# A change to a kernel

A Trainium2 kernel in Tile. Each change is traced through the code before it is run; then its result is given, and at the end why.

## The inputs

From the reference program:

~~~python
kernel_name = 'mk_conv_preact_d4_conv_nchw128_3db239'
~~~

The reference program's inputs, by name, type and shape:

~~~text
x: float32 [4, 128, 128, 128]
L0_conv_offset_w: float32 [27, 128, 3, 3]
L0_conv_offset_b: float32 [27]
L0_conv_weight: float32 [128, 128, 3, 3]
L1_conv_w3: float32 [16, 128, 5, 7]
L1_conv_w4: float32 [16, 16]
L1_conv_w5: float32 [128, 16]
L2_conv_pre_w: float32 [128]
L2_conv_pre_b: float32 [128]
L2_conv_post_w: float32 [128]
L2_conv_post_b: float32 [128]
L2_conv_dw_w: float32 [64, 1, 3, 3]
L2_conv_in_proj_w: float32 [256, 64]
L2_conv_conv_w: float32 [128, 1, 3, 3]
L2_conv_conv_b: float32 [128]
L2_conv_x_proj_w: float32 [4, 36, 128]
L2_conv_dt_w: float32 [4, 128, 4]
L2_conv_dt_b: float32 [4, 128]
L2_conv_A_logs: float32 [512, 16]
L2_conv_Ds: float32 [512]
L2_conv_out_norm_w: float32 [128]
L2_conv_out_norm_b: float32 [128]
L2_conv_out_proj_w: float32 [64, 128]
L3_conv_W: float32 [128, 128, 3, 3]
L3_conv_b: float32 [128]
~~~

## The kernel

This version passes the check below. Parts that the changes do not touch are left out, as marked.

~~~python
from contextlib import ExitStack
import numpy as np
import concourse.bass as bass
import concourse.tile as tile
from concourse import mybir
from concourse.masks import make_identity
from concourse._compat import with_exitstack
F32 = mybir.dt.float32
I32 = mybir.dt.int32
U32 = mybir.dt.uint32
AF = mybir.ActivationFunctionType
ALU = mybir.AluOpType
PSUM = bass.MemoryType.PSUM
DRAM = bass.MemoryType.DRAM
P = 128
H = 128
W = 128
HW = H * W
R = 4
N = R * W
NBLK = H // R
KK = 9
NST = 16
NDIR = 4
DTR = 4
HALF = P // 2
Q = 32
NG = 4
# ... lines 29 to 35 left out
ROWS = 16
BPS = ROWS // R
SB = 8
# ... lines 39 to 55 left out
def keep_order(tc, started):
    last = {}
    for ins in tc.nc.cur_bb.bb.instructions[started:]:
        before = last.get(ins.engine)
        if before is not None:
            tc.add_manual_dep(
                ins,
                before,
# ... lines 64 to 66 left out
        last[ins.engine] = ins.name
MORE = None
def weave(n, order, ready=lambda t: True):
    total = n + max(step[0] for group in order for step in group if step is not MORE)
    for t in range(total):
        while not ready(t):
            yield None
        left = iter(())
        for k, group in enumerate(order):
            for step in group:
                if step is MORE:
                    next(left, None)
                elif 0 <= t - step[0] < n:
                    more = step[1](t - step[0])
                    left = left if more is None else more
            yield (t + (k + 1) / len(order)) / total
        for _ in left:
            pass
@with_exitstack
def conv_preact_kernel(ctx: ExitStack, tc: tile.TileContext, a: dict, nb: int):
    nc = tc.nc
    x_in, out = a["x"], a["out"]
    const = ctx.enter_context(tc.tile_pool(name="const", bufs=1))
    small = ctx.enter_context(tc.tile_pool(name="small", bufs=2))
    dram = ctx.enter_context(tc.tile_pool(name="dram", bufs=2, space=DRAM))
    pss = ctx.enter_context(tc.tile_pool(name="scps", bufs=1, space=PSUM))
    psb = ctx.enter_context(tc.tile_pool(name="bgps", bufs=1, space=PSUM))
    def load(pool, src, shape, name, **kw):
        t = pool.tile(shape, F32, name=name, **kw)
        nc.sync.dma_start(t, src)
        return t
    def bank(which, name):
        return psb.tile([P, N], F32, name=name, tag=f"bank{which}")
    waiting = []
    beside = {}
    def store(dst, src, after=3, of=None):
        waiting.append([after, of, dst, src])
    def stored(of):
        return all(w[1] is not of for w in waiting)
    def tick():
        for w in waiting:
            w[0] -= 1
        due = [w for w in waiting if w[0] <= 0]
        waiting[:] = [w for w in waiting if w[0] > 0]
        for w in due:
            nc.sync.dma_start(*w[2:])
    def flush():
        while waiting:
            nc.sync.dma_start(*waiting.pop(0)[2:])
    ident = const.tile([P, P], F32, name="ident")
    make_identity(nc, ident)
    less = const.tile([P, P], F32, name="less")
    nc.vector.tensor_scalar_mul(less, ident, -1.0)
    started = len(tc.nc.cur_bb.bb.instructions)
    nc.scalar.preload_act_table_set(LOG_EXP)
# ... lines 122 to 128 stand in the diff
        return vec[:, i : i + 1]
    def eps_col(value, name):
        t = const.tile([P, 1], F32, name=name)
        nc.vector.memset(t, value)
        return t
    gn_eps = eps_col(GN_EPS, "gn_eps")
    pre_eps = eps_col(PRE_EPS, "pre_eps")
    out_eps = eps_col(OUT_EPS, "out_eps")
    minus = eps_col(-1.0, "minus")
    zero = const.tile([P, 2 * P], F32, name="zero")
    nc.vector.memset(zero, 0.0)
    wd = const.tile([P, NDIR, P], F32, name="wd")
    with ExitStack() as s:
        temp = s.enter_context(tc.tile_pool(name="temp", bufs=1))
        xdt = load(temp, a["xdt"], [DTR, NDIR, P], "xdt_sb")
        dtt = load(temp, a["dtt"], [DTR, NDIR, P], "dtt_sb")
        for k in range(NDIR):
            pw = bank(0, "pwd")
            nc.tensor.matmul(pw[:, 0:P], xdt[:, k, :], dtt[:, k, :], start=True, stop=True)
            nc.scalar.copy(wd[:, k, :], pw[:, 0:P])
    neg_a = load(const, a["alog"], [P, NDIR, NST], "neg_a")
    nc.scalar.activation(neg_a, neg_a, AF.Exp)
    nc.vector.tensor_scalar_mul(neg_a, neg_a, -1.0)
    ds = const.tile([P, 1], F32, name="ds")
    nc.vector.reduce_sum(ds, vec[:, V_DS : V_DS + NDIR], axis=mybir.AxisListType.X)
    def blk(t, i):
        return t[:, i * N : (i + 1) * N]
    def rows_of(t, y, n):
        return t[:, y * W : (y + n) * W].rearrange("p (r w) -> p r w", w=W)
    def flat(t):
        return t.rearrange("p r w -> p (r w)")
    def rsqrt(dst, src, eps):
        nc.scalar.activation(dst, src, AF.Ln, bias=eps)
        nc.scalar.activation(dst, dst, AF.Exp, scale=-0.5)
    def gn_affine(stats, which=0):
        both = bank(which, "pmv")
        mv = small.tile([P, 2], F32, name="mv")
        nc.vector.bn_aggr(mv, stats)
        pm = both[:, 0:1]
        nc.tensor.matmul(pm, gmat, mv[:, 0:1], start=True, stop=True)
        d = small.tile([P, 1], F32, name="gnd")
        nc.vector.tensor_sub(d, mv[:, 0:1], pm)
        e = small.tile([P, 1], F32, name="gne")
        nc.vector.scalar_tensor_tensor(e, d, d, mv[:, 1:2], ALU.mult, ALU.add)
# ... lines 173 to 177 left out
        nc.vector.scalar_tensor_tensor(sh, pm, -1.0, sc, ALU.mult, ALU.mult)
# ... lines 179 to 181 left out
    def image(name, parts=P):
        return dram.tile([parts, HW], F32, name=name)
    def layer0_table(st, spare=True):
        xb = x_in[st["b"]].rearrange("c h w -> c (h w)")
# ... lines 186 to 190 left out
        with ExitStack() as s:
            lp = s.enter_context(tc.tile_pool(name="l0l", bufs=2, side="right"))
            got = {}
            def fetch(j):
                got[j] = load(lp, xb[:, 2 * j * N : 2 * (j + 1) * N], [P, 2 * N], "xst", bufs=3)
            def measure(j):
                for i in range(2):
                    nc.vector.bn_stats(stats[:, 2 * j + i, :], blk(got[j], i))
# ... lines 199 to 209 left out
            def fetch_block(i):
                got["x", i] = load(lp, blk(xb, i), [P, N], "xt", bufs=4)
            def normalise(i):
                got["n", i] = xn = lp.tile([P, N], F32, name="xn", bufs=3)
                nc.scalar.activation(xn, got["x", i], AF.Identity, bias=sh, scale=sc)
                store(blk(xnd, i), xn)
            def turn(i):
                got["t", i] = pt = bank(2, "pt") if spare else pss.tile([P, N], F32, name="pt", tag="pa", bufs=2)
                for r in range(R):
                    nc.tensor.transpose(
                        pt[:, r * P : (r + 1) * P], got["n", i][:, r * W : (r + 1) * W], ident
                    )
            def put(i):
                y = i * R
                gt = lp.tile([P, R, P], F32, name="gt", bufs=4)
                nc.scalar.copy(gt, got["t", i])
# ... lines 226 to 235 left out
    def layer0(st):
        while "table" not in st:
            yield None
        xb = x_in[st["b"]].rearrange("c h w -> c (h w)")
        table, xnd = st["table"], st["xn"]
        keep, stats_out = image("x1d"), new_stats(st["b"], 1)
        with ExitStack() as s:
            wp = s.enter_context(tc.tile_pool(name="l0w", bufs=1))
            ow = load(wp, a["ow"], [P, KK, Q], "ow_sb")
            ob = load(wp, a["ob"].partition_broadcast(P), [P, Q], "ob_sb")
# ... lines 246 to 248 left out
            pp = s.enter_context(tc.tile_pool(name="l0p", bufs=2))
# ... lines 250 to 270 left out
            def fetch_strip(j):
                y0 = j * ROWS
                top, end = max(0, y0 - 1), min(H, y0 + ROWS + 1)
                xs = pp.tile([P, ROWS + 2, W], F32, name="xs", bufs=1)
                nc.sync.dma_start(xs[:, 0 : end - top, :], rows_of(xnd, top, end - top))
# ... lines 276 to 278 left out
            def positions(j):
# ... lines 280 to 284 left out
                for t, ty, tx in taps():
                    for q in range(BPS):
                        rs = row_span(y0 + q * R, ty, top)
                        if rs is not None:
                            (ro, rf), (co, cf) = rs, span(tx, W)
                            jobs[q].append((po3[q * Q : (q + 1) * Q, ro, co], ow[:, t, :], xs[:, rf, cf]))
                for n in range(KK):
                    for q in range(BPS):
                        if n < len(jobs[q]):
                            dst, wt, src = jobs[q][n]
                            nc.tensor.matmul(dst, wt, src, start=n == 0, stop=n == len(jobs[q]) - 1)
                    yield
                pos_c = mp.tile([P, N], F32, name="pos_c")
                nc.scalar.copy(pos_c, po)
                yield
                pt = bank(3, "ptp")
                for r in range(R):
                    nc.tensor.transpose(pt[:, r * P : (r + 1) * P], pos_c[:, r * W : (r + 1) * W], ident)
                yield
                off = mp.tile([P, ROWS, Q], F32, name="off")
                nc.vector.tensor_tensor(
                    off,
                    pt.rearrange("p (n c) -> p n c", c=Q),
                    ob.unsqueeze(1).to_broadcast([P, ROWS, Q]),
# ... lines 309 to 311 left out
                nc.scalar.activation(mask, off[:, :, 18:27], AF.Exp, scale=-1.0)
                yield
                got_axis = []
                for axis in range(2):
                    pos = mp.tile([P, ROWS, KK], F32, name=f"pos{axis}")
                    nc.vector.tensor_scalar(
                        pos, off[:, :, axis:18:2], -MAX_OFF, MAX_OFF, ALU.max, ALU.min
                    )
                    base = ybase if axis == 0 else xbase.unsqueeze(1).to_broadcast([P, ROWS, KK])
                    nc.vector.tensor_tensor(pos, pos, base, ALU.add)
                    got_axis.append((yield from floor_weights(pos.rearrange("p r k -> p (r k)"), axis)))
# ... lines 323 to 330 left out
                nc.vector.scalar_tensor_tensor(hy, hy, float(TW), hx, ALU.mult, ALU.add)
# ... lines 332 to 338 left out
            def where(n):
                i, k = divmod(n, KK)
                return i, k, i // BPS, i % BPS
            def gather(n):
                i, k, j, q = where(n)
                if k == 0:
                    got["x", i] = load(pp, blk(xb, i), [P, N], "xres", bufs=2)
                idx = got["i", j][1]
                got["g", n] = g = gp.tile([P, R, 4, P], F32, name="g")
                for r in range(R):
                    m = (r * BPS + q) * KK + k
                    nc.gpsimd.indirect_dma_start(
# ... lines 351 to 353 left out
                        in_offset=bass.IndirectOffsetOnAxis(ap=idx[:, m : m + 1], axis=0),
                    )
            def weigh_low(c):
                def one(n):
# ... lines 358 to 361 left out
                    for r in range(R):
                        nc.scalar.activation(
                            pw[:, r * P : (r + 1) * P] if c == 0 else g[:, r, c, :],
                            g[:, r, c, :], AF.Copy, scale=wv[:, r, q, k, c : c + 1],
                        )
                return one
            def weigh(n):
# ... lines 369 to 373 left out
                for r in range(R):
                    nc.vector.scalar_tensor_tensor(
                        v[:, r, :], g[:, r, 3, :], wv[:, r, q, k, 3:4], pw[:, r, :], ALU.mult, ALU.add
                    )
            def turn(n):
                v, g = got.pop(("v", n)), got.pop(("g", n))
                got["t", n] = pst = bank(1, "pst")
                for r in range(R):
                    dst = pst[:, r * P : (r + 1) * P]
                    nc.tensor.matmul(dst, g[:, r, 2, :], ident, start=True, stop=False)
                    nc.tensor.matmul(dst, v[:, r, :], ident, start=False, stop=True)
            def copy(n):
                got["c", n] = smp = pp.tile([P, N], F32, name="smp")
                nc.scalar.copy(smp, got.pop(("t", n)))
# ... lines 388 to 392 left out
            def add(n):
# ... lines 394 to 399 left out
                store(blk(keep, i), x1)
            per, strips = BPS * KK, H // ROWS
            ahead = {}
            def look(n):
                j, m = divmod(n, per)
# ... lines 405 to 407 left out
                if m > 1:
                    next(ahead.get(j + 1, iter(())), None)
                if m == per - 1:
                    for _ in ahead.get(j + 1, ()):
# ... lines 412 to 417 left out
            for n, _ in enumerate(positions(0)):
                yield share * min(1.0, (n + 1) / 21)
            order = [[(2, weigh_low(1)), (3, turn)], [(5, add), (0, gather), (2, weigh_low(2))],
                     [(2, weigh_low(0))], [(3, copy), (0, look)], [(2, weigh), (4, project)]]
# ... lines 422 to 427 left out
    def layer1(st):
# ... lines 429 to 431 left out
        with ExitStack() as s:
            wp = s.enter_context(tc.tile_pool(name="l1w", bufs=1))
            pp = s.enter_context(tc.tile_pool(name="l1p", bufs=2))
# ... lines 435 to 440 left out
            nc.scalar.copy(w54, pw[0:M, 0:P])
# ... lines 442 to 451 left out
            def fetch(i):
                if i % BPB == 0:
                    top, end = strip(i)
                    got["x", i // BPB] = xr = pp.tile([P, SB + 8, W], F32, name="xr")
                    nc.sync.dma_start(xr[:, 0 : end - top, :], rows_of(x1d, top, end - top))
            def normalise(i):
                j = i // BPB
                top, end = strip(i)
                if i % BPB == 0:
                    got["n", j] = pp.tile([P, SB + 8, W], F32, name="xn1", bufs=3)
                half = (end - top + 1) // 2
                o = slice(0, half) if i % BPB == 0 else slice(half, end - top)
                for y in range(o.start, o.stop, R):
                    sl = slice(y, min(y + R, o.stop))
                    nc.scalar.activation(
                        got["n", j][:, sl, :], got["x", j][:, sl, :], AF.Identity, bias=sh, scale=sc
                    )
            def rows_in(i):
# ... lines 470 to 472 left out
                use = [x for x in use if x[1] is not None]
                for n, (ky, (o, f)) in enumerate(use):
# ... lines 475 to 478 left out
            def copy(i):
                j, q = divmod(i, BPB)
                if q == 0:
                    got["t", j] = pp.tile([M, SB, W], F32, name="t")
                nc.scalar.copy(got["t", j][:, q * R : (q + 1) * R, :], got.pop(("p", i)))
            def move(i):
                j, q = divmod(i, BPB)
# ... lines 486 to 490 left out
            def fetch_block(i):
                got["r", i] = load(pp, blk(x1d, i), [P, N], "xr1", bufs=4)
            def columns_in(i):
                j, q = divmod(i, BPB)
# ... lines 495 to 498 left out
            def add(i):
# ... lines 500 to 502 left out
                store(blk(keep, i), x2)
            order = [[(0, fetch), (5, copy)], [(4, rows_in), MORE], [MORE], [(9, add)], [MORE],
# ... lines 505 to 508 left out
    def layer2_pre(st):
# ... lines 510 to 515 left out
        with ExitStack() as s:
            wp = s.enter_context(tc.tile_pool(name="l2w", bufs=1))
            pp = s.enter_context(tc.tile_pool(name="l2p", bufs=2))
# ... lines 519 to 527 left out
            for t in range(6):
                nc.vector.tensor_mul(convw[:, t, :], convw[:, t, :], inx)
                half = slice(t // 3 * HALF, (t // 3 + 1) * HALF)
                nc.vector.tensor_scalar_mul(diag[:, t % 3, half], eye2, dww[:, t : t + 1])
# ... lines 532 to 536 left out
            pb = bank(0, "pb0")[:, 0:1]
            nc.tensor.matmul(pb, cmat, sh, start=True, stop=True)
            shc = wp.tile([P, 1], F32, name="shc")
            nc.scalar.copy(shc, pb)
            yield 0.0
            got = {}
            def fetch(i):
                got["x", i] = load(pp, blk(x2d, i), [P, N], "xr2", bufs=3)
            def centre(i):
                got["d", i] = pd = bank(2, "pd2")
                nc.tensor.matmul(pd, cms, got.pop(("x", i)), start=True, stop=True)
            def square(i):
                pd = got.pop(("d", i))
                got["d", i] = d = pp.tile([P, N], F32, name="d2", bufs=3)
                nc.scalar.activation(d, pd, AF.Identity, bias=shc)
                got["s", i] = sq = pp.tile([P, N], F32, name="sq2", bufs=3)
                nc.scalar.activation(sq, pd, AF.Square, bias=shc)
# ... lines 554 to 558 left out
            def scale(i):
# ... lines 560 to 571 left out
            def affine(to_block):
                to = {0: slice(1, R + 1), -1: slice(R + 1, R + 2), 1: slice(0, 1)}[to_block]
                of = {0: slice(0, R), -1: slice(0, 1), 1: slice(R - 1, R)}[to_block]
                def one(i):
# ... lines 576 to 578 left out
                    for t, part in zip(window(i + to_block), (slice(HALF, P), low)):
                        nc.scalar.activation(
                            t[part, to, :], d[part, of, :], AF.Identity,
                            bias=vec[part, V_PREB : V_PREB + 1], scale=vec[part, V_PREW : V_PREW + 1],
# ... lines 583 to 588 left out
            def convolve(i):
# ... lines 590 to 597 left out
                for n, (t, ty, tx) in enumerate(use):
# ... lines 599 to 606 left out
            def copy(i):
                j, q = divmod(i, BPB)
                if q == 0:
                    got["us", j] = pp.tile([P, SB, W], F32, name="u2")
                    got["zs", j] = pp.tile([P, SB, W], F32, name="z2")
                sl = slice(q * R, (q + 1) * R)
                nc.scalar.activation(
                    flat(got["us", j][:, sl, :]), got.pop(("u", i)), AF.Identity, bias=col(V_CONVB)
                )
                yt = pp.tile([P, N], F32, name="yt")
                nc.scalar.copy(yt, got.pop(("y", i)))
                store(blk(yd, i)[low], yt[low])
                out = W if i == 0 else 0
                store(yd[HALF:P, i * N - W + out : (i + 1) * N - W], yt[HALF:P, out:])
# ... lines 621 to 623 left out
            def finish_strip(i):
                j, q = divmod(i, BPB)
                z = got["zs", j]
                nc.scalar.copy(flat(z[:, q * R : (q + 1) * R, :]), got.pop(("z", i)))
                if q < BPB - 1:
                    return
                u = got.pop(("us", j))
# ... lines 631 to 633 left out
                if "decays" in beside:
                    beside["decays"]()
# ... lines 636 to 644 left out
                o = y0 % CH
                nc.vector.tensor_copy(got["c"][:, :, o : o + SB].rearrange("p w h -> p h w"), u)
                if (y0 + SB) % CH == 0:
                    c0 = y0 + SB - CH
                    for q in range(4):
                        part = slice(q * W // 4, (q + 1) * W // 4)
                        store(
                            ucol.rearrange("p (w h) -> p w h", h=H)[:, part, c0 : c0 + CH],
                            got["c"][:, part, :], 3 + 3 * q,
                        )
            order = [[(6, convolve), (0, fetch), (2, centre)], [MORE], [MORE], [MORE], [(2, square)],
                     [MORE], [MORE], [(3, spread_variance)], [MORE], [MORE], [(3, invert)], [MORE],
                     [MORE], [(4, affine(-1))], [MORE], [(4, affine(0)), MORE], [(3, scale)], [(5, shift)],
                     [(4, affine(1)), MORE], [(6, copy)], [(6, gate)], [], [(6, finish_strip), MORE], [MORE], [MORE]]
            yield from weave(NBLK, order)
            flush()
        st["out"] = NBLK + 1
    def scan(pull):
        hp = ctx.enter_context(tc.tile_pool(name="sch", bufs=5, side="right"))
        bp = ctx.enter_context(tc.tile_pool(name="scb", bufs=2, side="right"))
        sp = ctx.enter_context(tc.tile_pool(name="scp", bufs=2, side="right"))
        seq = []
        for st in sts:
            for k in (0, 1, 3, 2):
                back = k >= 2
                order = reversed(range(NBLK)) if back else range(NBLK)
                seq += [(st, k, i, back) for i in order]
        carries = {}
        blocks = [{} for _ in seq] + [None]
        ahead = {"turn": -1, "made": 0}
        def decays(at):
            beside["decays"] = lambda: decays(at + 1)
            while ahead["made"] < min(at + 2, len(seq) * NST):
                decay(ahead["made"])
                ahead["made"] += 1
        def fetch(t):
            if t < len(seq):
                st, k, i, _ = seq[t]
                while st.get("out", 0) < (i + 1 if k == 0 else NBLK + 1):
                    pull()
                    tick()
                if "y" not in st:
                    st["y"] = image("yrow"), image("ycol")
# ... lines 688 to 695 stand in the diff
                carries[st["b"], k] = carry = small.tile([P, NST], F32, name="carry")
                nc.vector.memset(carry, 0.0)
            c["carry"] = carries[st["b"], k]
            u = c["u"]
            pdt = pss.tile([P, N], F32, name="pdt", tag="dub")
            nc.tensor.matmul(pdt, wd[:, k, :], u, start=True, stop=True)
            yield
# ... lines 703 to 711 stand in the diff
            one_e = sp.tile([P, N], F32, name="one_e", bufs=1)
            nc.scalar.activation(one_e, e, AF.Identity, bias=1.0)
            yield
            px = pss.tile([P, N], F32, name="pxbc", tag="dub")
            nc.tensor.matmul(px, xbc[:, k, :], u, start=True, stop=True)
            ln = sp.tile([P, N], F32, name="ln", bufs=1)
# ... lines 718 to 790 stand in the diff
        def finish(t):
            st, k, i, back = seq[t]
            y = sp.tile([P, N], F32, name="y", bufs=1)
            nc.scalar.copy(y, blocks[t]["y"])
# ... lines 795 to 812 stand in the diff
            for _ in prepare(t):
                for _ in range(3):
                    pull()
# ... lines 816 to 904 stand in the diff
        CH = 16
        BPC = CH // R
        keep, stats_out = image("x3d"), new_stats(st["b"], 3)
        yrow, ycol = st["y"]
        urow = st["u"][0]
        with ExitStack() as s:
            wp = s.enter_context(tc.tile_pool(name="l2tw", bufs=1))
            lp = s.enter_context(tc.tile_pool(name="l2tl", bufs=3))
            pp = s.enter_context(tc.tile_pool(name="l2tp", bufs=2))
            outt = load(wp, a["outt"], [P, P], "outt_sb")
            event = load(wp, a["event"], [P, P], "event_sb")
            cmd = wp.tile([P, P], F32, name="cmd")
            nc.vector.tensor_scalar_mul(cmd, cmat, ds)
            po = bank(0, "po0")
            nc.tensor.matmul(po[:, 0:P], outt, cmat, start=True, stop=True)
            owc = wp.tile([P, P], F32, name="owc")
            nc.scalar.copy(owc, po[:, 0:P])
            pe = bank(1, "pe0")
            nc.tensor.matmul(pe[:, 0:P], event, cmat, start=True, stop=True)
            evc = wp.tile([P, P], F32, name="evc")
            nc.scalar.copy(evc, pe[:, 0:P])
            got = {}
            def fetch_columns(n):
                y, q = (NBLK - 1 - n) * R // CH * CH, n % BPC
                if q == 0:
                    got["c", y] = lp.tile([P, W, CH], F32, name="ycols", bufs=2)
                part = slice(q * W // BPC, (q + 1) * W // BPC)
                nc.sync.dma_start(
                    got["c", y][:, part, :], ycol.rearrange("p (w h) -> p w h", h=H)[:, part, y : y + CH]
                )
            def fetch(i):
                got["in", i] = (
                    got["c", i * R // CH * CH],
                    load(lp, blk(yrow, i), [P, N], "yrl"),
                    load(lp, blk(urow, i), [P, N], "url"),
                )
            def fetch_gate(i):
                got["z", i] = load(lp, blk(st["z"], i), [P, N], "zl", bufs=5)
                got["y", i] = load(lp, blk(st["y1"], i), [P, N], "yl", bufs=5)
            def fetch_skip(i):
                got["x", i] = load(lp, blk(st["x2"], i), [P, N], "xl", bufs=4)
            def centre(i):
                cols, yr, ur = got.pop(("in", i))
                got["p", i] = pd = bank(0, "pd3")
                nc.tensor.matmul(pd, cmat, yr, start=True, stop=False)
                nc.tensor.matmul(pd, cmd, ur, start=False, stop=False)
                o = i * R % CH
                nc.tensor.matmul(
                    pd.rearrange("p (r w) -> p r w", w=W), cmat,
                    cols[:, :, o : o + R].rearrange("p w h -> p h w"), start=False, stop=True,
                )
            def square(i):
                p = got["p", i]
                got["d", i] = d = pp.tile([P, N], F32, name="d3", bufs=3)
                if engine is nc.gpsimd:
                    nc.scalar.copy(d, p)
# ... lines 961 to 968 left out
            def whiten(i):
                engine.tensor_mul(got["d", i], got.pop(("p", i)), got.pop(("s", i)))
            def colour(i):
                d = got["d", i]
                nc.scalar.activation(d, d, AF.Identity, bias=col(V_ONB), scale=col(V_ONW))
# ... lines 974 to 980 left out
            def square_out(i):
                p = got["q", i]
                got["e", i] = d = pp.tile([P, N], F32, name="d4", bufs=4)
                if engine is nc.gpsimd:
                    nc.scalar.copy(d, p)
# ... lines 986 to 993 left out
            def scale(i):
                engine.tensor_mul(got["e", i], got.pop(("q", i)), got.pop(("t", i)))
            def affine(i):
                d = got["e", i]
                nc.scalar.activation(d, d, AF.Identity, bias=col(V_POSTB), scale=col(V_POSTW))
# ... lines 999 to 1002 left out
            def measure(i):
                d = got.pop(("o", i))
                nc.vector.bn_stats(stats_out[:, i, :], d)
                store(blk(keep, i), d)
            def r(what):
                return lambda n: what(NBLK - 1 - n)
            def ready(n):
                return st["summed"] > min(max(n - 2, -1), NBLK - 1) and stored(st["y"])
            order = [[(2, r(fetch)), (3, r(fetch_gate)), (7, r(fetch_skip))], [(4, r(centre)), (6, r(gated))],
                     [(5, r(spread_variance))], [(9, r(affine))], [(0, fetch_columns), (10, r(measure))],
                     [(4, r(square)), (5, r(invert))], [], [(7, r(spread_out))], [(5, r(whiten)), (9, r(add))],
                     [(6, r(project))], [(7, r(invert_out))], [(5, r(colour))], [(8, r(scale))], [],
                     [(6, r(square_out))], []]
            if engine is nc.vector:
                order = [[(4, r(centre)), (2, r(fetch)), (3, r(fetch_gate)), (4, r(fetch_skip))],
                         [(6, r(scale))], [(0, fetch_columns), (7, r(measure))], [(4, r(square)), (6, r(affine))],
# ... lines 1019 to 1021 left out
            yield from weave(NBLK, order, ready)
            flush()
        st["x3"], st["stats3"] = keep, stats_out
    def layer3(st):
        x3d, stats = st["x3"], st["stats3"]
        ob = out[st["b"]].rearrange("c h w -> c (h w)")
        with ExitStack() as s:
            wp = s.enter_context(tc.tile_pool(name="l3w", bufs=1))
            pp = s.enter_context(tc.tile_pool(name="l3p", bufs=2))
# ... lines 1031 to 1041 left out
            def fetch(i):
                if i % BPB == 0:
                    top, end = strip(i)
                    got["x", i // BPB] = xr = pp.tile([P, SB + 2, W], F32, name="xr3", bufs=4)
                    nc.sync.dma_start(xr[:, 0 : end - top, :], rows_of(x3d, top, end - top))
            def normalise(i):
                j = i // BPB
                top, end = strip(i)
                if i % BPB == 0:
                    got["n", j] = pp.tile([P, SB + 2, W], F32, name="xn3", bufs=3)
                half = (end - top + 1) // 2
                o = slice(0, half) if i % BPB == 0 else slice(half, end - top)
                nc.scalar.activation(
                    got["n", j][:, o, :], got["x", j][:, o, :], AF.Identity, bias=sh, scale=sc
                )
            def convolve(i):
# ... lines 1058 to 1061 left out
                for t, ty, tx in taps():
                    rs = row_span(y, ty, top)
                    if rs is not None:
                        (ro, rf), (co, cf) = rs, span(tx, W)
                        jobs.append((p[:, ro, co], w[:, t, :], xn[:, rf, cf]))
                at = slice(y - top, y - top + R)
                for x in (0, W - 1):
                    jobs.append((p[:, :, x : x + 1], edge, xn[:, at, x : x + 1]))
# ... lines 1070 to 1072 left out
                for n, (dst, wt, src) in enumerate(jobs):
                    nc.tensor.matmul(dst, wt, src, start=n == 0, stop=n == len(jobs) - 1)
                    yield
            def add(i):
                y, top = i * R, strip(i)[0]
                o = pp.tile([P, N], F32, name="o")
                at = slice(y - top, y - top + R)
                nc.vector.scalar_tensor_tensor(
                    o, flat(got.pop(("p", i))), col(V_B3), flat(got["x", i // BPB][:, at, :]), ALU.add, ALU.add
                )
                store(blk(ob, i), o)
# ... lines 1084 to 1087 left out
    def chain(parts):
        total = sum(w for _, w in parts)
        done = 0.0
        for stage, w in parts:
            for f in stage:
                yield None if f is None else (done + w * f) / total
            done += w
    def abreast(one, other):
        at, then = 0.0, 0.0
        for at in one:
            yield 0.5 * (at + then)
            while then < min(1.0, 1.05 * at):
                then = next(other, 1.0)
                yield 0.5 * (at + then)
# ... lines 1102 to 1112 left out
    def together(main, side, share):
        at = 0.0
        def pull():
            nonlocal at
            f = next(side, 1.0)
            at = at if f is None else f
            return f is not None
        for f in main(pull):
            while at < f * share and pull():
# ... lines 1122 to 1125 left out
    last = nb - 1
    def loads(engine, stage, spare=False):
        for f in stage:
            beside["busy"], beside["spare"] = engine, spare
            yield f
        beside["busy"], beside["spare"] = None, False
    def head(b):
        st = sts[b]
        table = [(loads(None, layer0_table(st), True), 12)] if b < 2 else []
        return table + [(loads("POOL", layer0(st)), 28), (loads("PE", layer1(st), True), 14),
                (loads("PE", layer2_pre(st), True), 36)]
    def tail(b):
        load = "PE" if b + 1 < last else None
        engine = nc.vector if load else nc.gpsimd
        post, conv = loads(load, layer2_post(sts[b], engine), True), layer3(sts[b])
        if b + 2 > last:
# ... lines 1142 to 1150 left out
    drain(chain(first[2:-1]))
    begun = rest(first[-1][0], lambda: sts[0].get("out", 0) >= 4)
    def around(b):
        side = [(begun, 18)] if b == 0 else tail(b - 1)
        if b < last:
            return side + head(b + 1)
        load, rounds = sum(w for _, w in side), NBLK + 10
        side = [(stage, (NDIR * NBLK + LATE - rounds) * w / load) for stage, w in side]
        return side + [(loads(None, layer2_post(sts[b]), True), rounds)]
    over = 1 + LATE / (NDIR * NBLK)
    side = chain([(chain(around(b)), over if b == last else 1) for b in range(nb)])
    together(scan, side, nb / (nb - 1 + over))
    drain(layer3(sts[last]))
    keep_order(tc, started)
def layouts(i):
    def c(v):
        return np.ascontiguousarray(v)
    def taps_first(w):
        o, ci, kh, kw = w.shape
        return c(w.transpose(1, 2, 3, 0).reshape(ci, kh * kw, o))
    def rows(v, top, shape):
        z = np.zeros(shape, v.dtype)
        z[top : top + v.shape[0]] = v
        return z
    f = np.float32
    ka = np.arange(KK)
    eye = np.eye(P, dtype=f)
    x = {"x": c(i["x"])}
    ow = np.zeros((P, KK, Q), f)
    ow[:, :, 0:27] = taps_first(i["L0_conv_offset_w"])
    x["ow"] = ow
    x["ob"] = rows(i["L0_conv_offset_b"], 0, (Q,))
    x["w0"] = taps_first(i["L0_conv_weight"])
    x["w3"] = c(i["L1_conv_w3"].transpose(1, 2, 3, 0).reshape(P, 5, 7 * 16))
    x["w4"] = c(np.tile(i["L1_conv_w4"], (1, 7)))
    x["w5"] = c(i["L1_conv_w5"].T)
    x["inx"] = c(np.tile(i["L2_conv_in_proj_w"][:P].T, (2, 1)))
    x["inz"] = rows(i["L2_conv_in_proj_w"][P:].T, HALF, (P, P))
    cw, dw = i["L2_conv_conv_w"].reshape(P, KK).T, i["L2_conv_dw_w"].reshape(HALF, KK)
    x["convw"] = c(np.stack([rows(cw[0:3], 0, (6, P)), cw[3:9]]))
    x["dww"] = c(np.concatenate([dw[:, 3:9], rows(dw[:, 0:3].T, 0, (6, HALF)).T], axis=0))
    xp = i["L2_conv_x_proj_w"]
    x["xdt"] = c(xp[:, :DTR].transpose(1, 0, 2))
# ... lines 1194 to 1199 stand in the diff
    ow[:, 1::2] = i["L2_conv_out_proj_w"].T
    x["outt"] = c(ow.T)
    x["w_l3"] = taps_first(i["L3_conv_W"])
    v = [i[n] for n in ("L2_conv_pre_w", "L2_conv_pre_b", "L2_conv_post_w", "L2_conv_post_b", "L2_conv_conv_b",
                        "L2_conv_out_norm_w", "L2_conv_out_norm_b", "L3_conv_b")]
    x["vec"] = c(np.stack(v + list(i["L2_conv_dt_b"]) + list(i["L2_conv_Ds"].reshape(NDIR, P)), axis=1))
# ... lines 1206 to 1214 stand in the diff
    x["ybase"] = c(x["ybase"].reshape(H // ROWS, BPS, R, KK).transpose(0, 2, 1, 3).reshape(H, KK))
    x["xbase"] = (np.arange(W)[:, None] - 1 + ka % 3).astype(f)
    return x
def kernel(**inputs):
    import concourse.bacc as _bacc
    import concourse.tile as _tile
    from concourse import mybir as _mybir
    from concourse.bass_utils import run_bass_kernel_spmd as _run
    arrays = layouts({k: np.asarray(v) for k, v in inputs.items()})
    nc = _bacc.Bacc("TRN2", target_bir_lowering=False, num_devices=1)
    args, feed = {}, {}
    for name, v in arrays.items():
        feed[f"in_{name}_dram"] = v
        args[name] = nc.dram_tensor(f"in_{name}_dram", v.shape, _mybir.dt.from_np(v.dtype), kind="ExternalInput").ap()
    args["out"] = nc.dram_tensor("out_0_dram", arrays["x"].shape, F32, kind="ExternalOutput").ap()
    with _tile.TileContext(nc) as tc:
        conv_preact_kernel(tc, args, arrays["x"].shape[0])
    r = _run(nc, [feed], core_ids=[0])
    return r.results[0]["out_0_dram"]
~~~

## The check

Each version is built for the chip and then run in the instruction-level simulator with its race detector on. The run must end, and the outputs must be finite and agree with the reference within bounds. A version can fail by a data race, a semaphore race, a deadlock, NaN or inf, wrong values, a read of memory that it has not written, or a refusal by the build. The simulator fills memory that was never written with NaN and refuses most reads of bytes that still belong to an earlier tile. Tile gives a tile its slot at its first write; tiles of one tag take their slots in the order in which the code first writes them, while other ready work may be reordered; a deadlock over slots is found when the kernel is built.

## Change 1, to the kernel above

~~~diff
--- before.py
+++ after.py
@@ -122,7 +122,8 @@
     gmat = load(const, a["gmat"], [P, P], "gmat_sb")
     jmat = load(const, a["jmat"], [P, P], "jmat_sb")
     cmat = load(const, a["cmat"], [P, P], "cmat_sb")
-    gather = load(const, a["gather"], [P, NG, P], "gather_sb")
+    gather = load(const, a["gather"], [P, Q], "gather_sb")
+    xb = load(const, a["xb"], [P, NDIR, NG, P], "xb_sb")
     xbc = load(const, a["xbc"], [P, NDIR, P], "xbc_sb")
     vec = load(const, a["vec"], [P, NVEC], "vec_sb")
     def col(i):
@@ -688,8 +689,8 @@
                 us = st["u"]
                 if not stored(us[0]):
                     flush()
-                blocks[t]["u"] = load(sp, blk(us[k % 2], i), [P, N], "u", bufs=2)
-        def prepare(t, on_pe=False):
+                blocks[t]["u"] = load(sp, blk(us[k % 2], i), [P, N], "u", bufs=4)
+        def prepare(t):
             st, k, i, back = seq[t]
             c = blocks[t]
             if (st["b"], k) not in carries:
@@ -703,9 +704,8 @@
             dtb = col(V_DTB + k)
             e = sp.tile([P, N], F32, name="e", bufs=1)
             nc.scalar.activation(e, pdt, AF.Abs, bias=dtb)
-            steps = sp.tile([P, 2, N], F32, name="steps")
-            delta, du = steps[:, 0, :], steps[:, 1, :]
-            nc.scalar.activation(delta, pdt, AF.Relu, bias=dtb)
+            above = sp.tile([P, N], F32, name="above", bufs=1)
+            nc.scalar.activation(above, pdt, AF.Relu, bias=dtb)
             yield
             nc.scalar.activation(e, e, AF.Exp, scale=-1.0)
             yield
@@ -718,73 +718,74 @@
             nc.scalar.activation(ln, one_e, AF.Ln)
             yield
             nc.scalar.activation(one_e, one_e, AF.Identity, bias=minus)
-            bc = sp.tile([2 * NST, N], F32, name="bc")
+            bc = sp.tile([2 * NST, N], F32, name="bc", bufs=1)
             nc.scalar.copy(bc, px[0 : 2 * NST])
             c["bc"] = bcd = dram.tile([2, NST, N], F32, name="bcd", bufs=4)
             store(bcd.rearrange("j s t -> (j s) t"), bc)
             yield
-            if on_pe:
-                yield
-                yield
-                pd = pss.tile([P, N], F32, name="psum", tag="dub")
-                for n, (t, sign) in enumerate(((e, ident), (one_e, less), (ln, ident), (delta, ident))):
-                    nc.tensor.matmul(pd, sign, t, start=n == 0, stop=n == 3)
-                yield
-                nc.scalar.copy(delta, pd)
-                yield
-            else:
-                nc.gpsimd.tensor_sub(e, e, one_e)
-                yield
-                nc.gpsimd.tensor_add(ln, ln, e)
-                yield
-                nc.gpsimd.tensor_add(delta, delta, ln)
-                yield
+            yield
+            yield
+            pd = pss.tile([P, N], F32, name="psum", tag="dub")
+            for n, (t, sign) in enumerate(((e, ident), (one_e, less), (ln, ident), (above, ident))):
+                nc.tensor.matmul(pd, sign, t, start=n == 0, stop=n == 3)
+            yield
+            steps = sp.tile([P, 2, N], F32, name="steps", bufs=1)
+            delta, du = steps[:, 0, :], steps[:, 1, :]
+            nc.scalar.copy(delta, pd)
+            yield
             nc.gpsimd.tensor_mul(du, delta, u)
             c["steps"] = sd = dram.tile([P, 2 * N], F32, name="stepsd", bufs=4)
             store(sd, steps.rearrange("p j t -> p (j t)"))
         def spread_steps(t, g):
-            blocks[t]["p", g] = p = sp.tile([P, 2, N], F32, name="spread", bufs=3)
-            src = blocks[t]["steps"][g * Q : (g + 1) * Q]
-            nc.sync.dma_start(
-                p.rearrange("p j t -> p (j t)"), src.unsqueeze(1).to_broadcast([Q, P // Q, 2 * N])
-            )
-        def inputs_up(t, g):
-            blocks[t]["pdu", g] = p = pss.tile([P, N], F32, name="dub", tag="dub")
-            nc.scalar.copy(p, blocks[t]["p", g][:, 1, :])
-        def last_input(t, g):
+            blocks[t]["d", g] = p = sp.tile([P, N], F32, name="delta", bufs=6)
+            src = blocks[t]["steps"][g * Q : (g + 1) * Q, 0:N]
+            nc.sync.dma_start(p, src.unsqueeze(1).to_broadcast([Q, P // Q, N]))
+        def spread_products(t):
+            blocks[t]["du"] = p = sp.tile([P, NG, N], F32, name="du", bufs=1)
+            for g in range(NG):
+                src = blocks[t]["steps"][g * Q : (g + 1) * Q, N : 2 * N]
+                nc.sync.dma_start(p[:, g, :], src.unsqueeze(1).to_broadcast([Q, P // Q, N]))
+        def states_up(t, j):
             c = blocks[t]
-            c["h", g] = h = hp.tile([P, NG, N], F32, name="h")
-            nc.gpsimd.tensor_mul(h[:, NG - 1, :], c["p", g][:, 1, :], c["bb"][:, NG - 1, :])
-        def spread_states(t, what):
-            blocks[t][what] = p = bp.tile([P, NG, N], F32, name=what)
-            src = blocks[t]["bc"][("bb", "cb").index(what)].rearrange("(s n) t -> s (n t)", n=NG)
+            c["pb", j] = p = pss.tile([P, N], F32, name="dub", tag="dub")
+            nc.tensor.matmul(p, xb[:, seq[t][1], j, :], c["u"], start=True, stop=True)
+        def inputs(t, j, engine):
+            c = blocks[t]
+            c["h", j] = h = hp.tile([P, NG, N], F32, name="h")
+            b = c["pb", j] if engine is nc.vector else c["bb"]
+            engine.tensor_mul(h, c["du"], b.unsqueeze(1).to_broadcast([P, NG, N]))
+        def spread_inputs(t):
+            blocks[t]["bb"] = p = bp.tile([P, N], F32, name="bb", bufs=1)
+            src = blocks[t]["bc"][0].rearrange("(s n) t -> s n t", n=NG)[:, NG - 1, :]
+            nc.sync.dma_start(p, src.unsqueeze(0).to_broadcast([Q, P // Q, N]))
+        def spread_outputs(t):
+            blocks[t]["cb"] = p = bp.tile([P, NG, N], F32, name="cb")
+            src = blocks[t]["bc"][1].rearrange("(s n) t -> s (n t)", n=NG)
             nc.sync.dma_start(
                 p.rearrange("p n t -> p (n t)"), src.unsqueeze(0).to_broadcast([Q, P // Q, NG * N])
             )
         def decay(n):
             t, n = divmod(n, NST)
-            g, ng = divmod(n, NG)
+            j, g = divmod(n, NG)
             k = seq[t][1]
             turn = (ahead["turn"] + 1) % 3
             if turn == 2 and not beside.get("spare"):
                 turn = 0
             ahead["turn"] = turn
             pa = bank(3, "pa3") if turn == 2 else pss.tile([P, N], F32, name="pa", bufs=2)
-            nc.scalar.activation(pa, blocks[t]["p", g][:, 0, :], AF.Exp, scale=neg_a[:, k, n : n + 1])
+            at = g * NG + j
+            nc.scalar.activation(pa, blocks[t]["d", g], AF.Exp, scale=neg_a[:, k, at : at + 1])
             blocks[t]["a", n] = pa
-        def sums(t, g, half):
+        def sums(t, j):
             c = blocks[t]
             second = seq[t][3]
-            if g == 0 and half == 0:
+            if j == 0:
                 c["y"] = pss.tile([P, N], F32, name="yacc")
-            last = g == NG - 1 and half == 1
-            parts = (2 * half, 2 * half + 1)
-            if half and c.get(("added", g)):
-                parts = parts[:1]
-            for ng in parts:
+            last = j == NG - 1
+            for g in range(NG):
                 nc.tensor.matmul(
-                    c["y"], gather[:, g, :], c["h", g][:, ng, :],
-                    start=g == 0 and ng == 0, stop=last and ng == parts[-1] and not second,
+                    c["y"][g * Q : (g + 1) * Q, :], gather, c["h", j][:, g, :],
+                    start=j == 0, stop=last and not second,
                 )
             if last and second:
                 nc.tensor.matmul(c["y"], ident, c["before"], start=False, stop=True)
@@ -795,18 +796,14 @@
             store(blk(st["y"][k % 2], i), y, of=st["y"])
             blocks[t] = None
             st["summed"] = t % (NDIR * NBLK) + 1 - 3 * NBLK
-        def carry_on(t, g, half):
+        def carry_on(t, j):
             end = 0 if seq[t][3] else N - 1
-            n = g * NG + 2 * half
-            h = blocks[t]["h", g][:, 2 * half : 2 * half + 2, :]
-            nc.scalar.copy(blocks[t]["carry"][:, n : n + 2].unsqueeze(2), h[:, :, end : end + 1])
-        def outputs(t, g, half, engine=nc.gpsimd):
+            h = blocks[t]["h", j]
+            nc.scalar.copy(blocks[t]["carry"][:, j * NG : (j + 1) * NG].unsqueeze(2), h[:, :, end : end + 1])
+        def outputs(t, j, engine=nc.gpsimd):
             c = blocks[t]
-            h = c["h", g][:, 2 * half : 2 * half + 2, :]
-            engine.tensor_mul(h, h, c["cb"][:, 2 * half : 2 * half + 2, :])
-            if half and g % 2 and beside.get("busy") == "PE":
-                engine.tensor_add(h[:, 0, :], h[:, 0, :], h[:, 1, :])
-                c["added", g] = True
+            h = c["h", j]
+            engine.tensor_mul(h, h, c["cb"][:, j, :].unsqueeze(1).to_broadcast([P, NG, N]))
         for t in range(2):
             fetch(t)
         for t in range(2):
@@ -816,89 +813,76 @@
                     tick()
             fetch(t + 2)
         flush()
-        for what in ("bb", "cb"):
-            spread_states(0, what)
-        for g in range(2):
+        spread_inputs(0)
+        spread_outputs(0)
+        for g in range(NG):
             spread_steps(0, g)
-        inputs_up(0, 0)
+        spread_products(0)
+        states_up(0, 0)
         decays(-1)
         slots = len(seq) * NST
         for t, (st, k, i, back) in enumerate(seq):
             c = blocks[t]
             carry = c["carry"]
-            on_pe = beside.get("busy") == "POOL"
-            more = prepare(t + 2, on_pe) if t + 2 < len(seq) else iter(())
+            more = prepare(t + 2) if t + 2 < len(seq) else iter(())
             if t > 0:
                 fetch(t + 3)
-            for g in range(NG):
-                then = (t, g + 1) if g + 1 < NG else (t + 1, 0)
-                soon = (t, g + 2) if g + 2 < NG else (t + 1, g + 2 - NG)
-                before = (t, g - 1) if g else (t - 1, NG - 1)
-                earlier = (t, g - 2) if g > 1 else (t - 1, g + NG - 2)
-                ready = ("h", g) in c
-                if not ready:
-                    c["h", g] = hp.tile([P, NG, N], F32, name="h")
-                h, n = c["h", g], NG - 1 if ready else NG
-                nc.vector.tensor_tensor(
-                    h[:, 0:n, :], c["pdu", g].unsqueeze(1).to_broadcast([P, n, N]), c["bb"][:, 0:n, :], ALU.mult
-                )
-                on_vector = beside.get("busy") == "POOL"
+            on_vector = beside.get("busy") == "POOL"
+            c["by"] = nc.vector if on_vector else nc.gpsimd
+            for j in range(NG):
+                then = (t, j + 1) if j + 1 < NG else (t + 1, 0)
+                before = (t, j - 1) if j else (t - 1, NG - 1)
+                earlier = (t, j - 2) if j > 1 else (t - 1, j + NG - 2)
+                if ("h", j) not in c:
+                    inputs(t, j, nc.vector)
+                h = c["h", j]
                 if before[0] >= 0:
-                    carry_on(*before, 1)
-                if soon[0] < len(seq):
-                    spread_steps(*soon)
-                at = t * NST + g * NG
+                    carry_on(*before)
+                if t + 1 < len(seq):
+                    spread_steps(t + 1, j)
+                at = t * NST + j * NG
                 decays(at)
-                if g == 1:
-                    if t + 1 < len(seq):
-                        spread_states(t + 1, "bb")
-                if g == 2 and t + 1 < len(seq):
-                    spread_states(t + 1, "cb")
-                if g == 3 and back:
+                if j == 1 and t + 1 < len(seq):
+                    spread_inputs(t + 1)
+                if j == 2 and t + 1 < len(seq):
+                    spread_outputs(t + 1)
+                if j == 3 and back:
                     c["before"] = load(sp, blk(st["y"][k % 2], i), [P, N], "before", bufs=1)
-                for ng in range(NG):
-                    n = g * NG + ng
-                    if ng == 1:
+                for g in range(NG):
+                    n = j * NG + g
+                    if g == 1:
                         decays(at + 1)
-                        if before[0] >= 0 and not on_vector:
-                            outputs(*before, 1)
-                        if g > 1 and then[0] < len(seq) and not on_pe:
-                            inputs_up(*then)
+                        if t + 1 < len(seq) and j == (2 if c["by"] is nc.gpsimd else 3):
+                            spread_products(t + 1)
+                        if before[0] >= 0:
+                            outputs(*before, c["by"] if j % 2 else nc.gpsimd)
                         if earlier[0] >= 0:
-                            sums(*earlier, 1)
-                    if ng == 2 and g == 1 and t > 0:
+                            sums(*earlier)
+                    if g == 2 and j == 1 and t > 0:
                         finish(t - 1)
-                    if n % NST and ng != 2:
+                    if n and g != 2:
                         next(more, None)
-                    if ng == 2 and before[0] >= 0 and on_vector:
-                        outputs(*before, 1, nc.vector)
-                    if ng == 2:
-                        carry_on(t, g, 0)
+                    if g == 2:
                         decays(at + 2)
-                        if g % 2 and not on_vector and then[0] < len(seq):
-                            last_input(*then)
+                        if j == 0 and c["by"] is nc.gpsimd:
+                            inputs(t, NG - 1, nc.gpsimd)
                         next(more, None)
-                        if (g < 2 or on_pe) and then[0] < len(seq):
-                            inputs_up(*then)
-                    if ng == 3:
-                        outputs(t, g, 0, nc.vector if on_vector and g == NG - 1 else nc.gpsimd)
-                        if before[0] >= 0:
-                            sums(*before, 0)
-                    o, f = h[:, ng, :], c["a", n]
+                        if then[0] < len(seq) and not (then[1] == NG - 1 and c["by"] is nc.gpsimd):
+                            states_up(*then)
+                    o, f = h[:, g, :], c["a", n]
                     if back:
                         o, f = o[:, ::-1], f[:, ::-1]
                     nc.vector.tensor_tensor_scan(o, f, o, carry[:, n : n + 1], ALU.mult, ALU.add)
-                    if ng == 3:
+                    if g == 3:
                         decays(at + 3)
                     yield (t * NST + n + 1) / slots
             for _ in more:
                 pass
         t = len(seq) - 1
-        carry_on(t, NG - 1, 1)
-        outputs(t, NG - 1, 1)
-        sums(t, 2, 1)
-        sums(t, 3, 0)
-        sums(t, 3, 1)
+        carry_on(t, NG - 1)
+        outputs(t, NG - 1)
+        sums(t, 2)
+        sums(t, 3)
         finish(t)
         flush()
     def layer2_post(st, engine=nc.gpsimd):
@@ -1194,6 +1178,8 @@
     x["dtt"] = c(i["L2_conv_dt_w"].transpose(2, 0, 1))
     x["xbc"] = np.zeros((P, NDIR, P), f)
     x["xbc"][:, :, 0 : 2 * NST] = xp[:, DTR:].transpose(2, 0, 1)
+    bs = xp[:, DTR : DTR + NST].reshape(NDIR, P // Q, NG, P).transpose(3, 0, 2, 1)
+    x["xb"] = c(np.tile(bs, (1, 1, 1, Q)))
     al = i["L2_conv_A_logs"].reshape(NDIR, NG, Q, P // Q, NG)
     x["alog"] = c(al.transpose(2, 3, 0, 1, 4).reshape(P, NDIR, NST))
     ow = np.zeros((P, P), f)
@@ -1206,9 +1192,7 @@
     x["gmat"] = np.kron(np.eye(P // 4, dtype=f), np.full((4, 4), 0.25, f))
     x["jmat"] = np.full((P, P), 1.0 / P, f)
     x["cmat"] = eye - x["jmat"]
-    x["gather"] = np.zeros((P, NG, P), f)
-    for g in range(NG):
-        x["gather"][:, g, g * Q : (g + 1) * Q] = np.repeat(np.eye(Q, dtype=f), P // Q, axis=0)
+    x["gather"] = c(np.repeat(np.eye(Q, dtype=f), P // Q, axis=0))
     x["event"] = c(np.tile((np.repeat(np.eye(HALF, dtype=f), 2, axis=1) * (np.arange(P) % 2 == 0).astype(f)).T, (1, 2)))
     x["eye2"] = np.tile(np.eye(HALF, dtype=f), (2, 1))
     x["ybase"] = (np.arange(H)[:, None] - 1 + ka // 3).astype(f)
~~~

### Trace

1. Hunks in order.
- Constants: `gather` shrinks to [P, Q]; `xb` [P, NDIR, NG, P] is new.
- `u` goes from 2 to 4 buffers; `prepare` loses `on_pe`.
- In `prepare`, `above` is new, `steps` and `bc` get one buffer, and only the PE sum path remains.
- `spread` is replaced by `delta` (6 buffers, 2 KiB each) and `du` (1 buffer). `bb` becomes [P, N] with 1 buffer, and `states_up` uses PSUM tag `dub`.
- `decay` uses `at = g * NG + j`; `sums` writes 32-partition slices of `yacc`; `carry_on` and `outputs` take whole groups.
- The main loop is reordered so that j is the state group and g the channel group.
- Host side: `xb` is added and `gather` shrinks.

2. Layout. With p = 4q + s, `bs` transposes to (P, NDIR, n, s) and is tiled Q times, so column m of `xb[:, k, j, :]` is state s = m % 4, n = j. `alog` ends in (g, j), which matches `at = g * NG + j`. `spread_inputs` takes n = NG-1, the j = 3 group. Indices agree.

3. `sums`: `gather` [128, 32] goes into `c["y"][g*Q:(g+1)*Q, :]`, with output starts 0/32/64/96. The Trainium skill's PSUM page makes the `first_mm` clear per bank and quadrant, so four `start=j == 0` matmuls do not clear one another. The later `ident` matmul accumulates on all four. Legal and correct.

4. Operands. Vector `inputs` has one PSUM input (`pb`) and one SBUF input (`du`); the gpsimd form reads `bb` and `du`, both in SBUF. Both are allowed.

5. `dub` has one slot. `prepare` has 11 segments, run at n = 1..11: `pdt` written at n=1 and read at 2; `px` at 5 and 6; `psum` at 9 and 10. `states_up` follows `next(more)` at n = 2, 6, 10, 14, and its tile is read at the next group start. Lifetimes never cross.

6. `h`, 5 slots, order h0, h3, h1, h2. At j=1 start the live tiles are the previous h3 and the current h0, h3, h1, four in all. `sums` frees one at g=1. `du(t+1)` is written at n=9 (gpsimd) or n=13 (vector), after the last `inputs(t, …)`. `u(t+3)` replaces `u(t-1)`, finished in block t-1. These close.

7. Space per partition. Removed: 12288 + 16384 + 4096 + 2048 + 1920 = 36736. Added: u 4096, delta 12288, du 8192, above 2048, bb 2048, xb 8192 = 36864. Growth is 128 bytes; the total cannot be formed.

8. `delta`, 6 slots: when are its tiles released? Every d(t, g) is now read for all j: decay n reads `blocks[t]["d", g]` with g = n % 4. d(t,0) is read by decays 0, 4, 8, 12. In block t, `spread_steps(t + 1, j)` writes d(t+1, j) at the start of each j. At j=0 there are 5 live and at j=1 there are 6. At j=2 (n=8) d(t+1,2) is a seventh, and the first slot to come free is d(t,0), after decay 12.

9. Where is decay 12 issued? `decays(x)` makes up to x+1. At n=10, `decays(at + 2)` stops at 11; at n=11, `decays(at + 3)` after the scan makes 12. So the DMA traced at n=8 waits for an ACT instruction traced at n=11. `beside["decays"]` could advance it, but its printed caller is `layer2_pre.finish_strip` only.
At j=3, d(t+1,3) needs decay 13, which the following `decays(at)` makes at once; that one is harmless.

10. Can other SP work pass it? `keep_order` adds a dependency from each instruction to the preceding one on its engine. All SP DMAs traced after the n=8 spread therefore stay behind it, and likewise ACT work before decay 12 must go first. A cycle forms if anything feeding ACT before decay 12 needs an SP load traced between n=8 and n=11. The main loop itself: `prepare` at n=8..11 reads `e`, `one_e`, `ln`, `above`, none of them loaded then; `spread_outputs` and `spread_products` serve t+1. No cycle from the scan alone.

11. Side stages are pulled after each slot. Those pulled after n = 8, 9, 10 lie inside the window. Steady stages fetch a step or more ahead, many yields, so they mostly miss it. Stage starts do not: `layer2_post` loads `outt`, multiplies, and does `nc.scalar.copy(owc, …)` with no yield, and `layer0` loads `ow` before `positions(0)` multiplies with it.

12. Where do starts fall? `share` maps progress so that one `around(b)` with b < last spans 128 blocks, 2048 slots. For b=0 with nb ≥ 2 the weights are 18, 12, 28, 14, 36, sum 108. Starts:
- table: 18/108 × 2048 = 341.3, reached at n=341, slot 5 of its block.
- layer0: 30/108 × 2048 = 568.9, reached at n=568 = 35·16 + 8, slot 8.
- layer1: 1099.9, n=1099, slot 11, after decay 12.
- layer2_pre: 1365.3, slot 5.
The `layer2_post` starts lie at block boundaries. So layer0 lands just inside the window.

13. Follow block 35. At n=8 SP stops at d(36,2). After slot 8, `layer0` starts: `ow = load(wp, a["ow"], …)` queues behind it. `positions(0)` issues `nc.tensor.matmul(dst, wt, src, …)` with `ow` before its first yield, so PE waits for that load. Lines 412 to 417 before it are left out; a yield there of low progress would only be pulled again. At n=9 the `psum` matmuls queue behind on PE. At n=10 `nc.scalar.copy(delta, pd)` waits for them on ACT. At n=11 decay 12 is behind that copy on ACT. Decay 12 must release d(35,0) for the SP DMA: the cycle closes, SP to PE to ACT to SP.

14. Ordering of the DRAM copies: the `steps` store is queued at n=11 with 3 ticks, and the first read is in the next block. The tick calls in the scan loop are in left-out lines, so this rests on one per slot; the margin is five slots.

15. Weighing. The `delta` ring is short by one for three slots per block, and with program order fixed on every engine a stage that loads in that window, and whose use of the load feeds ACT before decay 12, closes a cycle; layer0's start is computed to fall there. What remains uncertain is the left-out stage lines. The forecast is a slot deadlock found at the build.

Verdict before the run: it deadlocks (chance of passing: 22 in 100).

### Result

The version deadlocked.

~~~text
DeadlockException: Deadlock detected!
Tile delta_22304 (needed by I-22305, InstDMACopy from kernel.py::742) is waiting for a slot of tag 'delta' (without tag= or offset=, a tile's tag is its name) of pool 'scp' (bufs=6); all of that tag's slots are held by delta_22034, delta_22078, delta_22130, delta_22177, delta_22218, delta_22260.
If the tiles on a line above must be live at the same time, raise bufs= for their tag or give some of them another tag.
  line 1214, in kernel: with _tile.TileContext(nc) as tc:
~~~

## Trying a fix

Steps 8 and 9 found this fault. The message's waiting write, `delta_22304` at I-22305, is likely the seventh `delta` tile, and the six holders `delta_22034` to `delta_22260` fill `bufs=6`. Each spread must follow the decay that frees its slot; reordering needs no extra space.

~~~diff
--- before.py
+++ after.py
@@ -839,6 +839,4 @@
                 if before[0] >= 0:
                     carry_on(*before)
-                if t + 1 < len(seq):
-                    spread_steps(t + 1, j)
                 at = t * NST + j * NG
                 decays(at)
@@ -876,4 +874,6 @@
                     if g == 3:
                         decays(at + 3)
+                        if t + 1 < len(seq):
+                            spread_steps(t + 1, j)
                     yield (t * NST + n + 1) / slots
             for _ in more:
~~~

`d(t+1,2)` is now traced after decay 12 and `d(t+1,3)` after decay 13, so neither waits for later work. The four loads still precede decays 18 and 19, which read the last two. Six slots suffice and no space is added. The store of `steps` gains margin. The remaining risk is a second fault, in the left-out stage lines or another ring; recounting `dub`, `h`, `u` and `du` found none. Chance of passing: 85 in 100.

The patched version passed the check.

The run confirms that this placement, with six slots, closes the reported fault; it does not test either new position alone, nor a chip, where the patched version was not run. This is a cure. It moves the requests for tiles 0, 1 and 3 later too, though none of them needed it, and gives up three slots of lead per tile. The try's "Each spread must follow the decay that frees its slot" is therefore too strict: as step 9 found, tile 3's request may stand before decay 13, because the next `decays(at)` traces that decay with no other work between. `bufs=7`, not run here, would also give tile 2's request a slot, but it takes 2 KiB more per partition against an unseen total.

## Why change 1 failed

A request for a ring's next tile has to be traced after the last read of the slot that it reuses, unless nothing ahead of that read in the fixed order of the engines needs work queued behind the request. Here `keep_order` fixes the order on each engine, and `decays` traces the last read of the slot at n=11, after the request at n=8.

Before the change, a `spread` tile was read only for its own channel group, in that group or the one before. Its three slots were refilled two groups ahead, after the last read.

On a chip. The build stops while the instructions are being ordered, so no program exists and nothing reaches a chip.

The trace in hindsight. Steps 8 and 9 decided it, and their counts hold on recount, as do the space sums of step 7.

Step 5 is false for blocks whose `by` is gpsimd: "`states_up` follows `next(more)` at n = 2, 6, 10, 14". There the call at n=10 is skipped, by `then[1] == NG - 1`. Its conclusion stands. Step 6 gives the order h0, h3, h1, h2 for every block, which is false where `by` is vector: there h3 is written last, at j=3, and three tiles are live at the start of j=1. Five slots still suffice. Step 10 lists too few operands: at n=10 and n=11 `prepare` also reads `pd`, `delta` and `u`. Of these only `u` is loaded, a block earlier, so its conclusion stands.

The cycle in steps 12 and 13, through `ow` in block 35, is possible but unconfirmed: the message names no block and no `ow`. It rests on left-out lines of `layer0` and of the table stage. Step 11's "so they mostly miss it" is a guess. Step 14 rests on unseen tick calls. The pass of the patched version bears out the count of the `delta` ring, not which stage closed the cycle.

To carry over. When a change reorders loops so that a tile is read across all outer trips, recount its last reader. Then compare the point where the last reader of the slot to be reused is traced with the point where the next tile of that tag is requested, on engines whose order is fixed.
